# A change to a kernel

A Trainium2 kernel in raw Bass. Each change is traced through the code before it is run; then its result is given, and at the end why.

## The inputs

From the reference program:

~~~python
kernel_name = 'mk_gnn_resnorm_d4_gnn_r8_b8fc40'
~~~

The reference program's inputs, by name, type and shape:

~~~text
x: float32 [12500, 64]
src: int32 [200000]
dst: int32 [200000]
edge_attr_32: float32 [200000, 32]
edge_attr_64: float32 [200000, 64]
edge_attr_64_n2: float32 [200000, 64]
edge_attr_64_n3: float32 [200000, 64]
L0_gnn_Wq: float32 [64, 64]
L0_gnn_bq: float32 [64]
L0_gnn_Wk: float32 [64, 64]
L0_gnn_bk: float32 [64]
L0_gnn_Wv: float32 [64, 64]
L0_gnn_bv: float32 [64]
L0_gnn_Ws: float32 [64, 64]
L0_gnn_bs: float32 [64]
L0_gnn_Wg: float32 [192, 1]
L0_gnn_bg: float32 [1]
L0_gnn_ln_g: float32 [64]
L0_gnn_ln_b: float32 [64]
L0_gnn_prelu_a: float32 []
L1_gnn_W: float32 [64, 128]
L1_gnn_attn_l: float32 [2, 64]
L1_gnn_attn_r: float32 [2, 64]
L1_gnn_bn_gamma: float32 [64]
L1_gnn_bn_beta: float32 [64]
L2_gnn_W_msg: float32 [128, 64]
L2_gnn_W_q: float32 [128, 64]
L2_gnn_W_k: float32 [128, 64]
L2_gnn_W_out: float32 [64, 64]
L2_gnn_gamma: float32 [64]
L2_gnn_beta: float32 [64]
L3_gnn_msg_w1: float32 [2, 96, 64]
L3_gnn_msg_b1: float32 [2, 64]
L3_gnn_msg_w2: float32 [2, 64, 64]
L3_gnn_msg_b2: float32 [2, 64]
L3_gnn_upd_w1: float32 [128, 64]
L3_gnn_upd_b1: float32 [64]
L3_gnn_upd_w2: float32 [64, 64]
L3_gnn_upd_b2: float32 [64]
~~~

## The kernel

This version passes the check below. Parts that the changes do not touch are left out, as marked.

~~~python
from contextlib import ExitStack
import numpy as np
import concourse.bass as bass
from concourse import mybir
F32 = mybir.dt.float32
I32 = mybir.dt.int32
U32 = mybir.dt.uint32
ALU = mybir.AluOpType
ACT = mybir.ActivationFunctionType
AX = mybir.AxisListType
P = 128
J = 28
# ... lines 13 to 18 left out
SYNC_ROWS = (slice(0, 32), slice(32, 64))
SCALAR_ROWS = (slice(64, 96), slice(96, P))
# ... lines 21 to 26 left out
def at(i, per, k):
    return i * per + k
def hold(e, sem, value, passed):
    e.wait_ge(sem, value)
    e.sem_inc(passed, 1)
def rows_of(i, b, size):
    return bass.ds(i * (2 * size) + b * size, size)
# ... lines 34 to 38 left out
class Program:
    def __init__(self, nc, ins, out, n_nodes, ctx):
        self.nc, self.ins, self.out, self.ctx = nc, ins, out, ctx
# ... lines 42 to 72 left out
        self.end_index = keep("end_index", [P, self.nodes_pp + 2 * G], U32)
        self.start_ix = keep("start_ix", [P, self.nodes_pp], U32)
        self.first_src = keep("first_src", [P, 3 * J], U32)
# ... lines 76 to 90 left out
        self.first_index = keep("first_index", [P, 1], U32)
        self.fix_from = keep("fix_from", [P, 1], U32)
        self.fix_to = keep("fix_to", [P, 1], U32)
# ... lines 94 to 133 left out
    nc, ins = p.nc, p.ins
    Q, T = p.find_rows // P, p.nodes_pp
    with ExitStack() as ctx:
        sb = lambda n, s, d=F32: ctx.enter_context(nc.sbuf_tensor(n, s, d))
        sem = lambda n: sems.enter_context(nc.semaphore(n))
# ... lines 139 to 237 left out
def search_phase(p, sems):
    nc, ins = p.nc, p.ins
# ... lines 240 to 244 left out
    with ExitStack() as ctx:
        sb = lambda n, s, d=F32: ctx.enter_context(nc.sbuf_tensor(n, s, d))
        sem = lambda n: sems.enter_context(nc.semaphore(n))
# ... lines 248 to 331 left out
        def _(e):
            for t in range(T):
                if t % G == 0:
                    after(e, s_counted, t // G - ring + 1)
                e.indirect_dma_start(picked[:, t % (ring * G), :], None, ins["dst_table"],
                                     bass.IndirectOffsetOnAxis(ap=p.row_u[:, t:t + 1], axis=0))\
# ... lines 338 to 341 left out
            for n in range(p.begun):
                e.indirect_dma_start(p.qv_tiles[n // J][:, n % J, :], None, p.qv_table,
                                     bass.IndirectOffsetOnAxis(ap=p.first_src[:, n:n + 1], axis=0))\
                    .then_inc(p.qv_gathered[n // J][n % J // QUAD], 16)
            e.indirect_dma_start(firsts[:, :], None, p.k_table,
                                 bass.IndirectOffsetOnAxis(ap=p.first_index[:, 0:1], axis=0)).then_inc(p.k_first, 16)
            for t in [*range(1, T), 0]:
# ... lines 349 to 351 left out
                if t == half:
                    e.wait_ge(s_endst, 16)
                    e.indirect_dma_start(fix_f[:, :], None, p.end_table,
                                         bass.IndirectOffsetOnAxis(ap=p.first_index[:, 0:1], axis=0))\
# ... lines 356 to 359 left out
                e.indirect_dma_start(p.k_edges, bass.IndirectOffsetOnAxis(ap=p.start_ix[:, t:t + 1], axis=0),
# ... lines 361 to 363 left out
        def _(e):
# ... lines 365 to 383 left out
            def take(u):
# ... lines 385 to 387 left out
                rows = slice(4 * u, 4 * u + 2 * n)
# ... lines 389 to 395 left out
                biased(k_all[:, rows, :], 2, 3)
                biased(p.aux[:, rows, :], 3, 4)
# ... lines 398 to 515 left out
                    last = e.matmul(proj_ps[:, i % QUAD, :, :].rearrange("p n f -> p (n f)"),
                                    x_t[u // 2 % 2][:, i % QUAD, :],
                                    p.w_nodes.rearrange("p n f -> p (n f)"), start=True, stop=True)
                last.then_inc(s_proj, 1)
            for b in (0, 1):
                turn(b)
            for u in range(len(units)):
                project(u)
                if u % 2 and u // 2 + 2 < len(batches):
                    turn(u // 2 + 2)
            e.wait_ge(s_last, 1)
            e.matmul(ps_b[:, 3, 0:1], shift[:, :], ends[:, T - 1:T], start=True, stop=True).then_inc(s_shifted, 1)
            e.wait_ge(to_pe, 1)
            e.matmul(ps_a[:, 0, :], tail_wide[:, :], p.ident[:, :], start=True, stop=True)
            for h in range(2):
                ins_ = e.transpose(ps_a[0:FD, 1 + h, 0:FD], p.w1[:, h * FD:(h + 1) * FD],
                                   p.ident[0:FD, 0:FD])
            ins_.then_inc(from_pe, 1)
            e.wait_ge(to_pe, 2)
            e.transpose(ps_a[:, 3, :], p.chain[:, :], p.ident[:, :])
            for k in range(2):
                e.matmul(ps_b[:, k, 0:FD], att_wide[:, k, :], w1_t[:, k, :], start=True, stop=True)
            for k in range(2):
                ins_ = e.matmul(ps_b[0:FD, 2, k:k + 1], w1_t[:, k, :], p.att_cols[:, 2 + k:3 + k],
                                start=True, stop=True)
            ins_.then_inc(from_pe, 1)
        @block.scalar
        def _(e):
            def move(b):
                n = len(batches[b])
                e.wait_ge(s_xps, b + 1)
                after(e, s_proj, 2 * (b - 1))
                e.activation(x_t[b % 2][:, 0:n, :], xt_ps[:, b % 2, 0:n, :], ACT.Copy).then_inc(s_xt, 1)
            def store(b):
                o, rows = b % outs, slice(8 * b, 8 * b + 2 * len(batches[b]))
                e.wait_ge(s_taken, min(2 * b + 2, len(units)))
                e.dma_start(p.qv_table.rearrange("(p t) f -> p t f", p=P)[:, rows, :],
                            qv_out[o][:, 0:2 * len(batches[b]), :]).then_inc(s_outst[o], 16)
                e.dma_start(p.k_table.rearrange("(p t) f -> p t f", p=P)[:, rows, :], k_all[:, rows, :])\
                    .then_inc(s_outst[o], 16)
            in_turn(len(batches), (0, move), (2, store))
            for u in range(outs):
                e.wait_ge(s_outst[u], stored(u))
class EdgePhase:
    def __init__(self, p, layer, ctx, gather_from, gather_into, parts=1, gathered=None, merged=False):
        nc = p.nc
        self.p, self.k = p, layer
        self.heads, self.depth = p.shape[layer]
        self.width = p.width[layer]
        self.rounds = p.chunks // 2
        self.gather_from, self.gather_into = gather_from, gather_into
        tag = f"edge{layer}"
        self.sb = lambda n, s, d=F32: ctx.enter_context(nc.sbuf_tensor(f"{tag}_{n}", s, d))
        self.ps = lambda n, s: ctx.enter_context(nc.psum_tensor(f"{tag}_{n}", s, F32))
        self.sem = lambda n: ctx.enter_context(nc.semaphore(f"{tag}_{n}"))
        h = self.heads
        self.summed_rows = h * (self.depth + 1) if h else self.depth
        self.val = [self.sb(f"val{b}", [P, self.summed_rows, J + 1]) for b in (0, 1)]
        self.sums = [self.sb(f"sums{b}", [P, J, self.width]) for b in (0, 1)]
        self.index = [self.sb(f"ix{b}", [P, J], U32) for b in (0, 1)]
        self.index_in = [self.sem(f"index_in{b}") for b in (0, 1)]
        self.attr_in = [self.sem(f"attr_in{b}") for b in (0, 1)]
        self.parts = parts
        self.begun = gathered is not None
        self.gathered = gathered if self.begun else \
            [[self.sem(f"gathered{b}_{c}") for c in range(parts)] for b in (0, 1)]
        self.alone = 2 if self.begun else 0
        self.rows_free = [self.sem(f"rows_free{b}") for b in (0, 1)]
        self.attr_free = [self.sem(f"attr_free{b}") for b in (0, 1)]
        self.ready = [self.sem(f"ready{b}") for b in (0, 1)]
        self.stored = [self.sem(f"stored{b}") for b in (0, 1)]
        self.val_free = [self.sem(f"val_free{b}") for b in (0, 1)]
        self.summed = self.sem("summed")
        self.part_summed, self.tail_ready = self.sem("part_summed"), self.sem("tail_ready")
        self.cut = 0
        self.passed = self.sem("passed")
        self.helped = layer in HELPED
        self.opening = self.alone + 1
        if self.helped:
            self.aside = self.sb("aside", [P, p.gather_width[layer]])
# ... lines 596 to 601 stand in the diff
            by_head = lambda a: a.rearrange("p (h j) -> p h j", h=h)
            self.peak = [self.sb(f"peak{b}", [P, h, J + 1]) for b in (0, 1)]
            self.weight_arg = self.sb("weight_arg", [P, h, J])
            self.decay_arg = self.sb("decay_arg", [P, h, J])
            self.merged = merged
            if self.merged:
                self.pens = by_head(self.sb("pens", [P, h * (J + 1)])[:, :])
                self.scores = by_head(self.in_bank(h * (J + 1)))
                self.pen_now, self.score = self.pens[:, :, 1:], self.scores[:, :, 1:]
                self.lag = by_head(self.in_bank(h * J))
            else:
                self.pen_now = self.in_bank(J)
                self.score = by_head(self.in_bank(h * J))
                self.lag = by_head(self.in_bank(h * J))
            self.weight = by_head(self.in_bank(h * J))
            self.to_exp, self.weighed, self.decayed = self.sem("to_exp"), self.sem("weighed"), self.sem("decayed")
    def in_bank(self, n):
        at_ = self.taken_of_bank
        self.taken_of_bank += n
        assert self.taken_of_bank <= 512
        return self.bank[:, at_:at_ + n]
    def sync(self, e, attrs, size=J):
        p = self.p
        out = p.sums[self.k].rearrange("(p j) f -> p j f", p=P)
        def load_index(b, now):
            e.dma_start(self.index[b][:, :], p.ins["src"][:, now]).then_inc(self.index_in[b], 16)
        def load(b, n):
            for tiles, of in attrs:
                e.dma_start(tiles[b], of[:, bass.ds(n * size, size), :]).then_inc(self.attr_in[b], 16)
        def store(b, now):
            e.dma_start(out[:, now, :], self.sums[b][:, :, :]).then_inc(self.stored[b], 16)
        for b in (0, 1):
            e.sem_inc(self.stored[b], 1)
            load(b, b)
        def turn(i, fetches=False, fetches_next=False):
            for b in (0, 1):
                for c in range(self.parts):
                    self.wait_part(e, i, b, c, placed=False)
                if b and self.helped and not fetches:
                    self.tell_last(e, i + 1)
                load_index(b, bass.ds(i * (2 * J) + (2 + b) * J, J))
# ... lines 643 to 656 stand in the diff
                turn(i, True, True)
            turn(self.rounds - 2, True, False)
        else:
            for i in range(self.alone):
                turn(i)
            with e.Fori(self.alone, self.rounds - 1) as i:
                turn(i)
        for b in (0, 1):
            if b and self.helped:
                self.tell_last(e, self.opening + 1)
            if b and self.cut:
                self.store_cut(e)
            e.wait_ge(self.ready[b], self.rounds)
            if b:
                e.wait_ge(self.tail_ready, 1)
            first, cut = (2 * self.rounds - 2 + b) * J, self.cut if b else 0
            e.dma_start(out[:, first + cut:first + J, :], self.sums[b][:, cut:J, :]).then_inc(self.stored[b], 16)
        for b in (0, 1):
            e.wait_ge(self.stored[b], self.all_stored(b))
# ... lines 676 to 704 stand in the diff
        with e.Fori(self.opening - 1, self.rounds - 2) as i:
            turn(i, True)
        turn(self.rounds - 2, False)
    def store_cut(self, e):
        first, out = (2 * self.rounds - 1) * J, self.p.sums[self.k].rearrange("(p j) f -> p j f", p=P)
        e.wait_ge(self.cut_laid, 1)
        e.dma_start(out[:, first:first + self.cut, :], self.sums[1][:, 0:self.cut, :]).then_inc(self.stored[1], 16)
    def all_stored(self, b):
        return 16 * (self.rounds + (1 if b and self.cut else 0)) + 1
    def gpsimd(self, e):
        for b in (0, 1):
            e.sem_inc(self.rows_free[b], 1)
        done = self.p.begun if self.begun else 0
        for i in range(self.rounds):
            for b in (0, 1):
                n = 2 * i + b
                u = self.buffer(i, b)[0]
                now = self.index[b][:, :] if n >= len(self.gathered) else self.p.first_src[:, n * J:(n + 1) * J]
                if n >= len(self.gathered):
                    e.wait_ge(self.index_in[b], 16 * i)
                    if self.begun and n in (3, 4):
                        e.wait_ge(self.rows_free[1 - b], 2)
                    else:
                        e.wait_ge(self.rows_free[b], i + 1)
                for j in range(J):
                    alone = self.helped and b == 1 and j == J - 1
                    if J * n + j < done or (alone and i in self.with_aside):
                        continue
                    e.indirect_dma_start(self.gather_into(u, j), None, self.gather_from,
                                         bass.IndirectOffsetOnAxis(ap=now[:, j:j + 1], axis=0))\
                        .then_inc(self.last_in if alone else self.gathered[u][j * self.parts // J], 16)
    def buffer(self, i, b):
        if not self.begun:
            return b, (i, 1, 1)
        if isinstance(i, int) and i < 2:
            return ((0, (0, 0, 1)), (1, (0, 0, 1)), (2, (0, 0, 1)), (0, (0, 0, 2)))[2 * i + b]
        return 1 - b, (i, 1, b)
    def wait_part(self, e, i, b, c, placed=True):
        u, (times, per, more) = self.buffer(i, b)
        columns = 16 * J // self.parts
        if c < self.parts - 1 or not self.helped:
            e.wait_ge(self.gathered[u][c], at(times, per * columns, more * columns))
            return
        if not self.begun:
            e.wait_ge(self.gathered[u][c], at(i, columns - 16 * b, columns - 16 * b))
        elif isinstance(i, int) and i < 2:
            e.wait_ge(self.gathered[u][c], (columns, columns - 16, columns, 2 * columns - 16)[2 * i + b])
        else:
            more = columns if b else -16
            if placed:
                e.wait_ge(self.gathered[u][c], at(i, columns - 16 * b, more))
            else:
                hold(e, self.gathered[u][c - 1], at(i, columns, columns * b), self.passed)
                hold(e, self.gathered[u][c], at(i, columns - 16 * b, more), self.passed)
        if b and placed:
            e.wait_ge(self.placed, at(i, 16, 16))
    def wait_gathered(self, e, i, b):
        for c in range(self.parts):
            self.wait_part(e, i, b, c)
    def wait_attrs(self, e, i, b, n):
        e.wait_ge(self.attr_in[b], at(i, 16 * n, 16 * n))
    def values(self, b):
        h, d = self.heads, self.depth
        return self.val[b][:, :, 1:].rearrange("p (h d) j -> p h d j", h=h)[:, :, 0:d, :]
    def weights(self, b):
        h, d = self.heads, self.depth
        return self.val[b][:, :, 1:].rearrange("p (h d) j -> p h d j", h=h)[:, :, d, :]
    def clear_carries(self, e):
        for b in (0, 1):
            e.sem_inc(self.val_free[b], 1)
        e.memset(self.val[1][:, :, J], 0.0)
        if self.heads:
            e.memset(self.peak[1][:, :, J], FAR)
            if self.merged:
                e.memset(self.pens[:, :, 0], FAR)
        e.drain()
    def carry_values(self, e, i, b):
        e.wait_ge(self.val_free[b], at(i, 1, 1))
        e.tensor_copy(self.val[b][:, :, 0], self.val[1 - b][:, :, J])
        if self.heads and self.merged:
# ... lines 785 to 791 left out
        h, peak, score, now = self.heads, self.peak[b], self.score, slice(first, end)
# ... lines 793 to 808 left out
    def exponentials(self, e, i, b, decay, more=None):
        now = slice(0, J) if more is None else self.columns(more)
        weights = self.weights(b) if more is None else self.by_head(self.part(more))[:, :, self.depth, :]
        e.wait_ge(self.to_exp, at(i, 2, 1 + b + (more or 0)))
        rows = decay.shape[2]
        e.activation(self.weight[:, :, now], self.weight_arg[:, :, now], ACT.Exp).then_inc(self.weighed, 1)
        e.activation(weights, self.weight_arg[:, :, now], ACT.Exp)
        for n in range(self.heads):
            last = e.activation(decay[:, n, :, 1:], bcast(self.decay_arg[:, n, now], 1, rows), ACT.Exp)
# ... lines 818 to 820 left out
    def wait_decay(self, e, i, b, more=0):
# ... lines 822 to 842 left out
        now = self.part(more)[:, first:first + n, :].rearrange("p f j -> p (f j)")
# ... lines 844 to 846 left out
        now = self.val[b][:, first:first + n, :].rearrange("p f j -> p (f j)")
# ... lines 848 to 883 left out
class Chained:
# ... lines 885 to 902 left out
    def gpsimd(self, e, drained=False):
# ... lines 904 to 909 left out
        e.indirect_dma_start(self.row[:, :], None, table,
                             bass.IndirectOffsetOnAxis(ap=ph.p.fix_from[:, 0:1], axis=0)).then_inc(self.got, 16)
        e.wait_ge(self.fixed, 1)
        e.indirect_dma_start(table, bass.IndirectOffsetOnAxis(ap=ph.p.fix_to[:, 0:1], axis=0),
# ... lines 914 to 974 left out
def edge_phase_0(p):
    nc = p.nc
    rows = 17
    with ExitStack() as ctx:
# ... lines 979 to 986 left out
        decay_flat = ph.ps("decay", [P, 2048])[:, 0:4 * rows * (J + 1)]
        decay = decay_flat.rearrange("p (h f j) -> p h f j", h=4, f=rows)
# ... lines 989 to 991 left out
        ph.split = 2 * rows
# ... lines 993 to 1057 left out
        def _(e):
            def turn_k(i, b, k):
                e.wait_ge(k_used, at(i, 2, k + 1))
                ph.wait_attrs(e, i if k < 2 else i + 1, b, 1)
                same = p.same[:, bass.ds(i * (2 * J) + k * J, J)]
# ... lines 1063 to 1084 left out
def edge_phase_1(p):
    nc = p.nc
    rows = 17
    with ExitStack() as ctx:
# ... lines 1089 to 1094 left out
        decay = ph.ps("decay", [P, 2, 512])[:, :, 0:rows * (J + 1)].rearrange("p h (f j) -> p h f j", f=rows)
# ... lines 1096 to 1186 left out
def edge_phase_2(p):
# ... lines 1188 to 1190 left out
    rows = 13
    with ExitStack() as ctx:
# ... lines 1193 to 1203 left out
        decay = ph.in_bank(rows * (J + 1)).rearrange("p (h f j) -> p h f j", h=1, f=rows)
# ... lines 1205 to 1216 left out
        ph.split = 3 * rows
        ph.cut, ph.cut_laid, cut_summed = J - 2 * QUAD, ph.sem("cut_laid"), ph.sem("cut_summed")
        def cut_decay(more):
            wide = 1 + (J - ph.cut if more else ph.cut)
            flat = decay.rearrange("p h f j -> p h (f j)")[:, :, 0:rows * wide]
# ... lines 1222 to 1328 left out
        def _(e):
# ... lines 1330 to 1356 left out
            def chunk(i, b):
# ... lines 1358 to 1367 left out
                for part in range(5):
                    ph.scan_rows(e, b, rows * part, rows, decay[:, 0, :, :])
                e.drain().then_inc(ph.summed, 1)
            def part_of_last(more):
# ... lines 1372 to 1383 left out
                for part in range(5):
                    last = ph.scan_part(e, more, rows * part, rows, cut_decay(more)[:, 0, :, :])
# ... lines 1386 to 1505 left out
class NodePhase:
    def __init__(self, p, layer, ctx, ends=(G,)):
# ... lines 1508 to 1514 left out
        self.sb = lambda n, s, d=F32: ctx.enter_context(nc.sbuf_tensor(f"{tag}_{n}", s, d))
        self.sem = lambda n: ctx.enter_context(nc.semaphore(f"{tag}_{n}"))
        self.ps = lambda n, s: ctx.enter_context(nc.psum_tensor(f"{tag}_{n}", s, F32))
        self.rows = self.sb("rows", [P, T, p.width[layer]])
# ... lines 1519 to 1533 left out
    def gather(self, e):
        for g in range(self.groups):
            for t in range(self.first[g], self.first[g] + self.sizes[g]):
                e.indirect_dma_start(self.rows[:, t, :], None, self.p.sums[self.layer],
                                     bass.IndirectOffsetOnAxis(ap=self.p.end_index[:, t:t + 1], axis=0))\
# ... lines 1539 to 1545 left out
    def shares(self, e, g, heads, depth):
        now, share = self.now(g), self.share
        rows = self.rows[:, now, 0:heads * (depth + 1)].rearrange("p t (h d) -> p t h d", h=heads)
        e.reciprocal(share[:, now, :], rows[:, :, :, depth])
# ... lines 1550 to 1552 left out
        return rows[:, :, :, 0:depth]
# ... lines 1554 to 1556 left out
        sem = lambda n: ph.sem(f"{name}_{n}")
# ... lines 1558 to 1567 left out
        now = self.ph.now(g)
# ... lines 1569 to 1575 left out
        now = self.ph.now(g)
# ... lines 1577 to 1608 left out
        sem = lambda n: ph.sem(f"{name}_{n}")
# ... lines 1610 to 1621 left out
        to, wide, n = self.tile_t[g % 2], self.wide, self.ph.sizes[g]
# ... lines 1623 to 1643 left out
        sem = lambda n: ph.sem(f"{name}_{n}")
# ... lines 1645 to 1674 left out
def node_phase_0(p):
    nc = p.nc
    T = p.nodes_pp
    with ExitStack() as ctx:
# ... lines 1679 to 1704 left out
        def _(e):
            ph.gather(e)
            for t in range(T):
                if t % G == 0:
                    e.wait_ge(er_ready, t // G + 1)
                e.indirect_dma_start(p.er_edges, bass.IndirectOffsetOnAxis(ap=p.start_ix[:, t:t + 1], axis=0),
# ... lines 1711 to 1713 left out
            e.indirect_dma_start(first_er[:, :], None, p.er_table,
                                 bass.IndirectOffsetOnAxis(ap=p.first_index[:, 0:1], axis=0))\
# ... lines 1716 to 1811 left out
def node_phase_1(p):
# ... lines 1813 to 1816 left out
    with ExitStack() as ctx:
# ... lines 1818 to 1836 left out
        norm = Norm(ph, "norm", ph.rows)
# ... lines 1838 to 1976 left out
def node_phase_2(p):
    nc = p.nc
    T = p.nodes_pp
    with ExitStack() as ctx:
# ... lines 1981 to 2062 left out
        def _(e):
# ... lines 2064 to 2069 left out
            def aggregate(g):
# ... lines 2071 to 2073 left out
                e.tensor_tensor(agg[:, now, :], ph.rows[:, now, 0:FD], share[:, now, :].to_broadcast([P, ph.sizes[g], FD]),
# ... lines 2075 to 2111 left out
def node_phase_3(p):
    nc = p.nc
    T = p.nodes_pp
    with ExitStack() as ctx:
# ... lines 2116 to 2119 left out
        norm = Norm(ph, "norm", ph.rows)
# ... lines 2121 to 2138 left out
        def _(e):
# ... lines 2140 to 2151 left out
            in_turn(groups,
                    (1, lambda g: times_w.turn(e, g, ph.rows[:, ph.now(g), :])),
# ... lines 2154 to 2169 left out
        def _(e):
# ... lines 2171 to 2192 left out
            def mean_hidden(g):
                now = ph.now(g)
                ph.wait_gathered(e, g)
                e.tensor_tensor(ph.rows[:, now, :], ph.rows[:, now, :], ph.share[:, now, :].to_broadcast([P, ph.sizes[g], P]), ALU.mult)
# ... lines 2197 to 2221 left out
def gnn_program(nc, ins, out, n_nodes):
    with ExitStack() as top:
        p = Program(nc, ins, out, n_nodes, top)
        with nc.reset_on_exit(), ExitStack() as sems:
# ... lines 2226 to 2232 left out
            with ExitStack() as early:
# ... lines 2234 to 2238 left out
                p.before = early_sb("before", [P, P])
# ... lines 2240 to 2242 left out
                p.row_u = early_sb("found_row_u", [P, p.nodes_pp], U32)
# ... lines 2244 to 2262 left out
def laid_out(inputs, edges_pp, nodes_pp, find):
# ... lines 2264 to 2286 left out
    arrays["src_aside"] = np.ascontiguousarray(ends.transpose(1, 0))
# ... lines 2288 to 2302 left out
~~~

## The check

Each version is built for the chip and then run in the instruction-level simulator with its race detector on. The run must end, and the outputs must be finite and agree with the reference within bounds. A version can fail by a data race, a semaphore race, a deadlock, NaN or inf, wrong values, a read of memory that it has not written, or a refusal by the build. The simulator fills memory that was never written with NaN and refuses most reads of bytes that still belong to an earlier tile.

## Change 1, to the kernel above

~~~diff
--- before.py
+++ after.py
@@ -596,6 +596,7 @@
             self.sync_in, self.scalar_in = self.sem("sync_in"), self.sem("scalar_in")
             self.placed, self.last_in = self.sem("placed"), self.sem("last_in")
             self.scalar_passed = self.sem("scalar_passed")
+            self.numbers, self.numbers_in = self.sb("numbers", [1, P], U32), self.sem("numbers_in")
         self.bank = self.ps("bank", [P, 512])
         self.taken_of_bank = 0
         if h:
@@ -643,14 +644,16 @@
                 hold(e, self.attr_free[b], at(i, 1, 1), self.passed)
                 load(b, i * 2 + (2 + b))
                 if b == 0 and fetches:
-                    self.fetch(e, i, SYNC_ROWS[1], self.sync_in)
-                    self.place(e, i)
+                    self.fetch(e, SYNC_ROWS[1], self.sync_in)
+                    self.place(e, i, fetches_next)
                 if b == 1 and fetches_next:
                     hold(e, self.placed, at(i, 16, 16), self.passed)
-                    self.fetch(e, i + 1, SYNC_ROWS[0], self.sync_in)
+                    hold(e, self.numbers_in, at(i - (self.opening - 1), 16, 16), self.passed)
+                    self.fetch(e, SYNC_ROWS[0], self.sync_in)
                 hold(e, self.ready[b], at(i, 1, 1), self.passed)
                 store(b, rows_of(i, b, J))
         if self.helped:
+            self.load_numbers(e, self.opening)
             for i in range(self.opening):
                 turn(i, False, i == self.opening - 1)
             with e.Fori(self.opening, self.rounds - 2) as i:
@@ -676,29 +679,34 @@
     @property
     def with_aside(self):
         return range(self.opening, self.rounds - 1) if self.helped else range(0)
-    def fetch(self, e, i, rows, landed):
+    def fetch(self, e, rows, landed):
         for first in range(rows.start, rows.stop, BATCH):
             now = slice(first, min(first + BATCH, rows.stop))
             _, numbers = self.p.nc.values_load_multi_w_load_instructions(
-                self.p.ins["src_aside"][bass.ds(i, 1), now],
+                self.numbers[:, now],
                 engines=[e.engine], min_val=0, max_val=self.p.n_rows - 1,
                 skip_runtime_bounds_check_because="src holds node numbers below n_nodes")
             for r, number in zip(range(now.start, now.stop), numbers):
                 e.dma_start(self.aside[r:r + 1, :], self.gather_from[bass.ds(number, 1), :]).then_inc(landed, 16)
-    def place(self, e, i):
+    def place(self, e, i, more):
         fetched = i - self.opening
         hold(e, self.sync_in, at(fetched, 16 * OF_SYNC, 16 * OF_SYNC), self.passed)
         hold(e, self.scalar_in, at(fetched, 16 * (P - OF_SYNC), 16 * (P - OF_SYNC)), self.passed)
+        if more:
+            self.load_numbers(e, i + 1)
         hold(e, self.rows_free[1], at(i, 1, 1), self.passed)
         u = self.buffer(i, 1)[0]
         e.dma_start(self.gather_into(u, J - 1), self.aside[:, :]).then_inc(self.placed, 16)
+    def load_numbers(self, e, i):
+        e.dma_start(self.numbers[:, :], self.p.ins["src_aside"][bass.ds(i, 1), :]).then_inc(self.numbers_in, 16)
     def tell_last(self, e, n):
         e.wait_ge(self.last_in, 16 * n)
         e.sem_inc(self.placed, 16)
     def scalar_rows(self, e, i, b):
         if b == 0:
             hold(e, self.placed, at(i, 16, 16), self.scalar_passed)
-        self.fetch(e, i + 1, SCALAR_ROWS[b], self.scalar_in)
+            hold(e, self.numbers_in, at(i - (self.opening - 1), 16, 16), self.scalar_passed)
+        self.fetch(e, SCALAR_ROWS[b], self.scalar_in)
     def scalar_rounds(self, e, turn):
         for i in range(self.opening - 1):
             turn(i, False)
~~~

### Trace

1. Hunks in order.
 - `__init__`: adds `numbers`, an SBUF tensor `[1, P]` U32, and the semaphore `numbers_in`, for helped layers.
 - `sync`: `fetch` loses its round argument, `place` gains `fetches_next`, a hold on `numbers_in` precedes the `SYNC_ROWS[0]` fetch, and `load_numbers(e, self.opening)` precedes the first turn.
 - `fetch`: the register loads read `self.numbers[:, now]` in SBUF instead of a DRAM row of `src_aside`.
 - `place`: with `more`, it issues `load_numbers(e, i + 1)` after the `sync_in` and `scalar_in` holds and before the `rows_free[1]` hold.
 - `load_numbers`: one DMA into `numbers`, 16 on `numbers_in`.
 - `scalar_rows`: a hold on `numbers_in` when `b == 0`, and the fetch without its round.

2. First trip on sync. Let o be `self.opening` (1 or 3, since `alone` is 0 or 2). `load_numbers(e, o)` fetches row o, and `numbers_in` goes to 16 when it lands. Turns 0 to o-2 neither fetch nor place. Turn o-1 runs `turn(i, False, True)`. At `b == 1` it holds `placed`, then `numbers_in` at `at(0, 16, 16)` = 16, and then reads rows 0 to 31 of `numbers`. The bytes were written under the same name, and the full count of 16 was awaited, so this first read is of landed data with the numbers of round o. The old call used `i + 1` = o, the same row.

3. Middle trip, turn o in the `Fori`. At `b == 0`, `fetch(SYNC_ROWS[1])` reads columns 32 to 63. There is no new hold there. Could the buffer hold another row? Only `place` reloads it, and `place(o, True)` follows this fetch on the same engine. Sync already held 16 in turn o-1. So the buffer holds row o, and the old argument `i` was o. Then `place` loads row o+1, which brings `numbers_in` to 32. At `b == 1` the hold is `at(o - (o-1), 16, 16)` = 32, and `SYNC_ROWS[0]` is read for round o+1. The values match.

4. Does the reload overwrite numbers that scalar still reads? This write-after-read hazard is new, because each round formerly read its own DRAM row. Scalar reads columns 64 to 127 for round o in `scalar_rows(o-1, 0)` and `scalar_rows(o-1, 1)`. Each batch loads its registers, and then issues one DMA per number whose source address needs that number, with `.then_inc(landed, 16)`. `place(o)` first holds `scalar_in` at `at(0, 16*(P-OF_SYNC), 16*(P-OF_SYNC))`, which is every scalar row of that round. `OF_SYNC` is in the unprinted lines; with the printed slices it would be 64, giving 1024. All 64 DMAs can have landed only after all their registers were loaded. A full total across many DMAs cannot be met with one of them missing, unless increments of the next round intrude.

5. Can they intrude? Scalar begins the next round's fetch only after its hold on `placed` at `at(i, 16, 16)`, with i = o. That count is completed by the DMA at the end of `place(o)`, which follows the `scalar_in` hold. So no increment of round o+1 can fill the sum for round o. The same reasoning covers `sync_in` for sync's own reads: rows 0 to 31 were read in turn o-1 and rows 32 to 63 just before, both ahead of the hold on the same engine.

6. Scalar against the new row. For i = o-1, `scalar_rows` at `b == 0` holds `numbers_in` at 16. For i = o it holds at 32, met by the load in `place(o)`. At `b == 1` there is no hold, but the engine passed it at `b == 0`, and no reload can happen until its own second half lands. So the missing hold at `b == 1` is harmless. Whether both rows of `scalar_rows` are called in order inside `turn` is in lines the diff leaves out; the code of `scalar_rounds` shows the bounds `self.opening - 1` to `self.rounds - 2`.

7. Is `numbers_in` shared by two DMAs in flight? The DMA page of the Trainium skill warns that a wait on a shared semaphore can be filled by a later DMA's early increments. Load o+1 is issued in turn o, after sync held 16 in turn o-1. Load o+2 is issued in turn o+1, after sync held 32 in turn o. One load is in flight at a time. Can the count pass scalar's wait before scalar arrives? The next load needs scalar's rows of that round landed, so scalar has already passed its wait. Each wait is met by one set of increments.

8. Last trips. The `Fori` ends at i = rounds-3, where `place` loads row rounds-2 and sync fetches `SYNC_ROWS[0]` for it. The number of loads is 1 + (rounds-2-o) = rounds-1-o. The last hold, on sync and on scalar, is at i = rounds-3: 16*(rounds-3-o+1)+16 = 16*(rounds-1-o). This is equal. `turn(rounds-2, True, False)` calls `place(..., False)`, so no extra load is issued and nothing lands after the phase. Its `SYNC_ROWS[1]` fetch reads row rounds-2, as required.

9. Could the moves form a cycle? Sync issues the reload after holds that existed before, and before the hold on `rows_free[1]`. The reload waits on no compute engine. Scalar waits for `placed(i)` and then for `numbers_in`, whose DMA was issued earlier on sync than the `placed` DMA. Sync's added hold has its DMA issued in the same turn. For i = o-1, `placed` comes from `tell_last`, and the load precedes all turns. No cycle appears.

10. Legality. The load copies one row of 128 words. Its source dtype is set in lines left out; `index`, also U32, is loaded by plain sync DMA from `src`, and `numbers` has that same dtype. A cast would need the GpSimd queue, but no printed line shows a differing dtype. The register load takes `[1, n]` on a single partition, the same shape as before, now in SBUF; the Trainium skill does not say that a sequencer is barred from this. The new tensor costs 512 bytes per partition; the total cannot be formed from the printed lines. One more semaphore per helped phase is small beside the 256 on the core, of which some are reserved.

11. Neighbours of the added instructions. On sync, `load_numbers` sits between the `scalar_in` hold and the `rows_free` hold, so the wait is passed before the DMA is issued. On scalar, both holds use `scalar_passed`, so no second engine increments `passed`. At the phase's end `numbers` is idle: the last load was held by sync and scalar's last reads are covered by the final `scalar_in` hold.

12. Weighing. No fault was found in counts, rows or order. The riskiest new access is the single-buffered overwrite of `numbers` while scalar might read it, closed by `hold(e, self.scalar_in, at(fetched, ...), self.passed)` ahead of `load_numbers`. What remains is the unseen dtype and the space total. The forecast is a pass.

Verdict before the run: it passes the check (chance of passing: 84 in 100).

### Result

The version passed the check.

## Why change 1 passed

A near version failed with a semaphore race:

~~~text
SemaphoreRace: Pool (I-8537) clears semaphore 192:edge0_numbers_in from 400 to 0 but is not ordered after these increments of it, which may then land after it:
  SP (I-2828) (incremented it to 400)
~~~

From that version to this one:

~~~diff
--- before.py
+++ after.py
@@ -646,5 +646,5 @@
                 if b == 0 and fetches:
                     self.fetch(e, SYNC_ROWS[1], self.sync_in)
-                    self.place(e, i)
+                    self.place(e, i, fetches_next)
                 if b == 1 and fetches_next:
                     hold(e, self.placed, at(i, 16, 16), self.passed)
@@ -689,9 +689,10 @@
             for r, number in zip(range(now.start, now.stop), numbers):
                 e.dma_start(self.aside[r:r + 1, :], self.gather_from[bass.ds(number, 1), :]).then_inc(landed, 16)
-    def place(self, e, i):
+    def place(self, e, i, more):
         fetched = i - self.opening
         hold(e, self.sync_in, at(fetched, 16 * OF_SYNC, 16 * OF_SYNC), self.passed)
         hold(e, self.scalar_in, at(fetched, 16 * (P - OF_SYNC), 16 * (P - OF_SYNC)), self.passed)
-        self.load_numbers(e, i + 1)
+        if more:
+            self.load_numbers(e, i + 1)
         hold(e, self.rows_free[1], at(i, 1, 1), self.passed)
         u = self.buffer(i, 1)[0]
~~~

The easiest place to break was the last turn. `place` for turn i loads the numbers of round i + 1, and `turn(self.rounds - 2, True, False)` has no later fetch to hold that load. Here `fetches_next` is False, so `if more:` skips it.

The loads then number 1 + (rounds - 2 - opening) = rounds - 1 - opening. The last hold, at i = rounds - 3, asks for 16 * (rounds - 1 - opening), so every increment of `numbers_in` is waited for.

The near version called `self.load_numbers(e, i + 1)` in every turn that places, one load more. Its message names `edge0_numbers_in`, cleared by Pool (I-8537) from 400 and not ordered after the SP increment I-2828 that made it 400. 400 is 25 loads, which is rounds - opening in that version; the last printed hold then asks for 384, so the increment to 400 by I-2828 is the extra load of the last turn, and no hold waits for it. The rule, from the message, is that a clear must be ordered after every earlier increment of its semaphore.

Inside the loop the single buffer is safe because `place` holds `sync_in` and `scalar_in` for the round's full counts before reloading. Those DMAs need register values already read from `numbers`. The next round's scalar fetch waits on `placed`, so it cannot fill that count early.

The trace in hindsight. The forecast was right. Step 8 decided it: it counted rounds - 1 - opening loads against the last hold and saw that the final turn issues none, which is where the near version failed. Steps 4 and 5 close the overwrite of `numbers`.

Step 9 is false where it says "The reload waits on no compute engine": `place` holds `scalar_in` first, and those DMAs are issued by the Scalar engine. The step's conclusion of no cycle agrees with the result.

Step 4 rested on the unprinted `OF_SYNC`, step 6 on the unseen scalar `turn`, and step 10 on the unseen dtype and space total. The pass settles that the build accepts the load, the SBUF register read and the space; it does not settle these for a chip.

To carry over. When a loop prefetches the next round into one buffer, count the loads against the holds through the last turn: a final load that nothing waits for can leave its increment unordered with the semaphore's clear at exit, as it did in the near version.
